# A change to a kernel

A Trainium2 kernel in Tile. Each change is traced through the code before it is run; then its result is given, and at the end why.

## The inputs

The reference program's inputs, by name, type and shape:

~~~text
x: float32 [1, 64, 256, 128]
L0_conv_norm_w: float32 [4, 64]
L0_conv_in_proj_w: float32 [4, 256, 64]
L0_conv_conv_w: float32 [4, 128, 1, 4]
L0_conv_conv_b: float32 [4, 128]
L0_conv_x_proj_w: float32 [4, 36, 128]
L0_conv_dt_proj_w: float32 [4, 128, 4]
L0_conv_dt_proj_b: float32 [4, 128]
L0_conv_A_log: float32 [4, 128, 16]
L0_conv_Dp: float32 [4, 128]
L0_conv_out_proj_w: float32 [4, 64, 128]
L0_conv_tlin_w: float32 [128, 64]
L0_conv_tlin_b: float32 [64]
L0_conv_flin_w: float32 [128, 64]
L0_conv_flin_b: float32 [64]
L1_conv_gln_g: float32 [64]
L1_conv_gln_b: float32 [64]
L1_conv_prelu_a: float32 [1]
L1_conv_W_ih_f: float32 [256, 512, 5]
L1_conv_b_ih_f: float32 [256]
L1_conv_W_hh_f: float32 [256, 64, 1]
L1_conv_b_hh_f: float32 [256]
L1_conv_W_ih_b: float32 [256, 512, 5]
L1_conv_b_ih_b: float32 [256]
L1_conv_W_hh_b: float32 [256, 64, 1]
L1_conv_b_hh_b: float32 [256]
L1_conv_W_proj: float32 [128, 64, 8]
L1_conv_b_proj: float32 [64]
~~~

## The kernel

This version passes the check below.

~~~python
from contextlib import ExitStack
import concourse.bass as bass
import concourse.tile as tile
from concourse import mybir
from concourse._compat import with_exitstack
from concourse.masks import make_identity
F32 = mybir.dt.float32
AF = mybir.ActivationFunctionType
ALU = mybir.AluOpType
AX = mybir.AxisListType
PSUM = bass.MemoryType.PSUM
P = 128
C = 64
T = 256
F = 128
NS = 16
RANK = 4
NTOK = 512
RMS_EPS = 1e-5
GLN_EPS = 1e-8
WIN = 8
NWIN = T // WIN
HID = 64
LF = 61
NQ = 8
FH = F // 2
HALF = T // 2
EDGES = (0, 1, LF - 2, LF - 1)
class Mamba:
    def __init__(self, ctx, tc, d):
        nc = tc.nc
        self.nc, self.tc = nc, tc
        cp = ctx.enter_context(tc.tile_pool(name="m_const", bufs=1))
        self.ident = cp.tile([P, P], F32, name="ident")
        make_identity(nc, self.ident)
        self.sel = cp.tile([P, NS, P], F32, name="sel")
        for k in range(4):
            rows = slice(32 * k, 32 * k + NS)
            nc.vector.tensor_copy(
                self.sel[rows],
                self.ident[rows, rows].unsqueeze(2).to_broadcast([NS, NS, P]),
            )
        self.ones_lo = cp.tile([P, P], F32, name="ones_lo")
        self.ones_hi = cp.tile([P, P], F32, name="ones_hi")
        for t, on, off in (
            (self.ones_lo, slice(0, C), slice(C, P)),
            (self.ones_hi, slice(C, P), slice(0, C)),
        ):
            nc.vector.memset(t[on], 1.0 / C)
            nc.vector.memset(t[off], 0.0)
        self.eps = cp.tile([P, 1], F32, name="eps")
        nc.vector.memset(self.eps, RMS_EPS)
        self.cb = cp.tile([P, 4], F32, name="cb")
        self.dtb = cp.tile([P, 4], F32, name="dtb")
        dp = cp.tile([P, 4], F32, name="dp")
        normw = cp.tile([C, 4], F32, name="normw")
        nc.sync.dma_start(out=self.cb, in_=d["conv_b"])
        nc.sync.dma_start(out=self.dtb, in_=d["dt_b"])
        nc.sync.dma_start(out=dp, in_=d["Dp"])
        nc.sync.dma_start(out=normw, in_=d["norm_w"])
        self.A = cp.tile([P, 4, NS], F32, name="A")
        nc.sync.dma_start(out=self.A, in_=d["A_log"])
        nc.scalar.activation(self.A, self.A, AF.Exp)
        nc.vector.tensor_scalar(self.A, self.A, -1.0, None, ALU.mult)
        self.G1, self.G2, self.Wz, self.Wdt, self.Wbc, self.Dd, self.W2 = ([] for _ in range(7))
        self.W3, self.lin_b = [], []
        with tc.tile_pool(name="m_prep", bufs=2) as pp, tc.tile_pool(
            name="m_prep_ps", bufs=2, space=PSUM
        ) as ps:
            lins = []
            for i, n in enumerate(("tlin", "flin")):
                lin = pp.tile([C, 2, C], F32, name=n, tag=n, bufs=1)
                nc.sync.dma_start(out=lin, in_=d[n + "_w"].rearrange("(h i) o -> i h o", h=2))
                lins.append(lin)
                b = cp.tile([C, 1], F32, name=n + "b", tag=n + "b")
                nc.sync.dma_start(out=b, in_=d[n + "_b"].rearrange("(c o) -> c o", o=1))
                self.lin_b.append(b)
                w3 = cp.tile([P, 2, C], F32, name=f"w3{i}", tag=f"w3{i}")
                nc.vector.memset(w3, 0.0)
                nc.vector.tensor_add(w3[0:C, 0], lin[:, 0], lin[:, 1])
                nc.vector.tensor_add(w3[0:C, 0], w3[0:C, 0], self.ident[0:C, 0:C])
                nc.vector.tensor_copy(w3[C:P, 1], w3[0:C, 0])
                self.W3.append(w3)
            for i in range(4):
                win = pp.tile([C, 2 * P], F32, name="win", tag="win")
                nc.sync.dma_start(out=win, in_=d["in_proj"][i])
                cw = pp.tile([C, 4, P], F32, name="cw", tag="cw")
                nc.sync.dma_start(out=cw, in_=d["conv_w"][i].partition_broadcast(C))
                xpd = pp.tile([RANK, P], F32, name="xpd", tag="xpd")
                nc.sync.dma_start(out=xpd, in_=d["x_proj_dt"][i])
                dtw = pp.tile([RANK, P], F32, name="dtw", tag="dtw")
                nc.sync.dma_start(out=dtw, in_=d["dt_proj"][i])
                xbc = pp.tile([P, 2, NS], F32, name="xbc", tag="xbc")
                nc.sync.dma_start(out=xbc, in_=d["x_proj_bc"][i].rearrange("e (j s) -> e j s", j=2))
                ow = pp.tile([C, P], F32, name="ow", tag="ow")
                nc.sync.dma_start(out=ow, in_=d["out_proj"][i])
                nc.vector.tensor_scalar(win, win, normw[:, i : i + 1], None, ALU.mult)
                wz = cp.tile([C, P], F32, name=f"wz{i}", tag=f"wz{i}")
                nc.vector.tensor_copy(wz, win[:, P : 2 * P])
                self.Wz.append(wz)
                taps = ((3, 2), (1, 0)) if i % 2 == 0 else ((2, 3), (0, 1))
                for j, keep in enumerate((self.G1, self.G2)):
                    g = cp.tile([P, P], F32, name=f"g{j}{i}", tag=f"g{j}{i}")
                    nc.vector.tensor_mul(g[0:C], win[:, 0:P], cw[:, taps[j][0]])
                    nc.vector.tensor_mul(g[C:P], win[:, 0:P], cw[:, taps[j][1]])
                    keep.append(g)
                pw = ps.tile([P, P], F32, name="pw", tag="pw")
                nc.tensor.matmul(pw, lhsT=xpd, rhs=dtw, start=True, stop=True)
                wdt = cp.tile([P, P], F32, name=f"wdt{i}", tag=f"wdt{i}")
                nc.vector.tensor_copy(wdt, pw)
                self.Wdt.append(wdt)
                wbc = cp.tile([P, 4, 32], F32, name=f"wbc{i}", tag=f"wbc{i}")
                nc.vector.memset(wbc, 0.0)
                for k in range(4):
                    nc.vector.tensor_copy(wbc[:, k, 0:NS], xbc[:, k % 2, :])
                self.Wbc.append(wbc.rearrange("p k s -> p (k s)"))
                dd = cp.tile([P, P], F32, name=f"dd{i}", tag=f"dd{i}")
                nc.vector.tensor_scalar(dd, self.ident, dp[:, i : i + 1], None, ALU.mult)
                self.Dd.append(dd)
                po = ps.tile([P, C], F32, name="po", tag="po")
                nc.tensor.matmul(po, lhsT=ow, rhs=lins[i // 2][:, i % 2], start=True, stop=True)
                w2 = cp.tile([P, C], F32, name=f"w2{i}", tag=f"w2{i}")
                nc.vector.tensor_copy(w2, po)
                self.W2.append(w2)
class Stage:
    def __init__(self, ctx, m, stage, L, X):
        nc, tc = m.nc, m.tc
        self.m, self.nc, self.tc = m, nc, tc
        self.stage, self.L, self.X = stage, L, X
        self.nseq = NTOK // L
        self.time = stage == 0
        n = f"s{stage}_"
        self.io = ctx.enter_context(tc.tile_pool(name=n + "io", bufs=2))
        self.wk = ctx.enter_context(tc.tile_pool(name=n + "wk", bufs=2))
        self.st = ctx.enter_context(tc.tile_pool(name=n + "st", bufs=2))
        fixed = ctx.enter_context(tc.tile_pool(name=n + "fixed", bufs=1))
        self.ps_mm = ctx.enter_context(tc.tile_pool(name=n + "mm", bufs=3, space=PSUM))
        self.ps_bc = ctx.enter_context(tc.tile_pool(name=n + "bc", bufs=1, space=PSUM))
        self.ps_y = ctx.enter_context(tc.tile_pool(name=n + "y", bufs=1, space=PSUM))
        self.unp = []
        for k in range(2):
            t = fixed.tile([P, self.nseq, L + 6], F32, name=f"unp{k}", tag=f"unp{k}")
            nc.gpsimd.memset(t, 0.0)
            self.unp.append(t)
        self.dA = []
        for d in range(2):
            row = []
            for k in range(2):
                t = fixed.tile([P, 2, self.nseq, L], F32, name=f"dA{d}{k}", tag=f"dA{d}{k}")
                nc.gpsimd.memset(t, 0.0)
                row.append(t)
            self.dA.append(row)
    def seqs(self, ap):
        return ap.rearrange("p (n l) -> p n l", n=self.nseq)
    def head(self, ch, src):
        nc, m, L, nseq = self.nc, self.m, self.L, self.nseq
        unp = self.unp[ch % 2]
        if self.time:
            u = self.io.tile([C, nseq, L], F32, name="u", tag="u", bufs=3)
            nc.sync.dma_start(out=u, in_=src[:, ch * nseq : (ch + 1) * nseq, :])
            blocks = [(slice(0, C), slice(0, nseq), u, m.ones_lo[0:C])]
        else:
            u = self.io.tile([P, nseq // 2, L], F32, name="u", tag="u", bufs=3)
            rows = slice(ch * nseq // 2, (ch + 1) * nseq // 2)
            nc.gpsimd.tensor_copy(u, self.X[:, rows, :])
            blocks = [
                (slice(0, C), slice(0, nseq // 2), u, m.ones_lo),
                (slice(C, P), slice(nseq // 2, nseq), u, m.ones_hi),
            ]
        sq = self.io.tile(list(u.shape), F32, name="sq", tag="sq")
        nc.gpsimd.tensor_mul(sq, u, u)
        pm = self.ps_mm.tile([P, NTOK], F32, name="pm", tag="mm")
        for _, cols, _, ones in blocks:
            nc.tensor.matmul(self.seqs(pm)[:, cols], lhsT=ones, rhs=sq, start=True, stop=True)
        rs = self.io.tile([P, nseq, L], F32, name="rs", tag="rs")
        nc.scalar.activation(rs, self.seqs(pm), AF.Ln, bias=m.eps)
        nc.scalar.activation(rs, rs, AF.Exp, scale=-0.5)
        for rows, cols, ub, _ in blocks:
            nc.vector.tensor_mul(unp[0:C, cols, 3 : 3 + L], ub[rows], rs[rows, cols])
            nc.vector.tensor_mul(unp[C:P, cols, 4 : 4 + L], ub[rows], rs[rows, cols])
        out = []
        for d in range(2):
            i = 2 * self.stage + d
            first, second = (3, 1) if d == 0 else (4, 6)
            px = self.ps_mm.tile([P, NTOK], F32, name="px", tag="mm")
            nc.tensor.matmul(self.seqs(px), lhsT=m.G1[i], rhs=unp[:, :, first : first + L], start=True, stop=False)
            nc.tensor.matmul(self.seqs(px), lhsT=m.G2[i], rhs=unp[:, :, second : second + L], start=False, stop=True)
            xs = self.wk.tile([P, NTOK], F32, name="xs", tag=f"xs{d}")
            nc.scalar.activation(xs, px, AF.Silu, bias=m.cb[:, i : i + 1])
            pz = self.ps_mm.tile([P, NTOK], F32, name="pz", tag="mm")
            nc.tensor.matmul(self.seqs(pz), lhsT=m.Wz[i], rhs=unp[0:C, :, 3 : 3 + L], start=True, stop=True)
            zs = self.wk.tile([P, NTOK], F32, name="zs", tag=f"zs{d}")
            nc.scalar.activation(zs, pz, AF.Silu)
            out.append((xs, zs))
        for d in range(2):
            i = 2 * self.stage + d
            xs, zs = out[d]
            pv = self.ps_mm.tile([P, NTOK], F32, name="pv", tag="mm")
            nc.tensor.matmul(pv, lhsT=m.Wdt[i], rhs=xs, start=True, stop=True)
            e = self.wk.tile([P, NTOK], F32, name="e", tag="e", bufs=1)
            r = self.wk.tile([P, NTOK], F32, name="r", tag="r", bufs=1)
            lw = self.wk.tile([P, NTOK], F32, name="lw", tag="lw", bufs=1)
            w1 = self.wk.tile([P, NTOK], F32, name="w1", tag="w1", bufs=1)
            nc.scalar.activation(e, pv, AF.Abs, bias=m.dtb[:, i : i + 1])
            nc.scalar.activation(r, pv, AF.Relu, bias=m.dtb[:, i : i + 1])
            nc.scalar.activation(e, e, AF.Exp, scale=-1.0)
            nc.scalar.activation(lw, e, AF.Ln, bias=1.0)
            nc.gpsimd.tensor_scalar(w1, e, 1.0, -1.0, ALU.add, ALU.add)
            nc.gpsimd.tensor_sub(e, e, w1)
            nc.gpsimd.tensor_add(lw, lw, e)
            dt = self.wk.tile([P, NTOK], F32, name="dt", tag=f"dt{d}")
            nc.gpsimd.tensor_add(dt, lw, r)
            dtx = self.wk.tile([P, NTOK], F32, name="dtx", tag=f"dtx{d}")
            nc.gpsimd.tensor_mul(dtx, dt, xs)
            pb = self.ps_mm.tile([P, NTOK], F32, name="pb", tag="mm")
            nc.tensor.matmul(pb, lhsT=m.Wbc[i], rhs=xs, start=True, stop=True)
            bc = self.wk.tile([P, NTOK], F32, name="bc", tag=f"bc{d}")
            nc.scalar.copy(bc, pb)
            out[d] = (xs, zs, dt, dtx, bc)
        return u, out
    def scan(self, d, ins):
        nc, m, L = self.nc, self.m, self.L
        i = 2 * self.stage + d
        xs, zs, dt, dtx, bc = ins
        y = self.ps_y.tile([P, NTOK], F32, name="y", tag="y")
        nc.tensor.matmul(y, lhsT=m.Dd[i], rhs=xs, start=True, stop=False)
        step = slice(None) if d == 0 else slice(None, None, -1)
        live = slice(1, L) if d == 0 else slice(0, L - 1)
        pending = None
        def add_up(g, h):
            for j in range(2):
                last = g == NS // 2 - 1 and j == 1
                nc.tensor.matmul(y, lhsT=m.ident, rhs=h[:, j], start=False, stop=last)
        for g in range(NS // 2):
            bb = self.ps_bc.tile([P, 2, NTOK], F32, name="bb", tag="bb")
            cc = self.ps_bc.tile([P, 2, NTOK], F32, name="cc", tag="cc")
            for k, to in ((0, bb), (1, cc)):
                for j in range(2):
                    rows = slice(64 * j + 32 * k, 64 * j + 32 * k + NS)
                    nc.tensor.matmul(
                        to[:, j], lhsT=m.sel[rows, 2 * g + j], rhs=bc[rows], start=True, stop=True
                    )
            if pending is not None:
                add_up(*pending)
            dA = self.dA[d][g % 2]
            for j in range(2):
                s = 2 * g + j
                nc.scalar.activation(
                    dA[:, j, :, live], self.seqs(dt)[:, :, live], AF.Exp, scale=m.A[:, i, s : s + 1]
                )
            bx = self.st.tile([P, 2, NTOK], F32, name="bx", tag="bx")
            nc.vector.tensor_mul(bx, bb, dtx.unsqueeze(1).to_broadcast([P, 2, NTOK]))
            h = self.st.tile([P, 2, NTOK], F32, name="h", tag="h", bufs=3)
            nc.vector.tensor_tensor_scan(
                h.rearrange("p j n -> p (j n)")[:, step],
                dA.rearrange("p j n l -> p (j n l)")[:, step],
                bx.rearrange("p j n -> p (j n)")[:, step],
                0.0,
                ALU.mult,
                ALU.add,
            )
            nc.vector.tensor_mul(h, h, cc)
            pending = (g, h)
        add_up(*pending)
        yz = self.wk.tile([P, NTOK], F32, name="yz", tag=f"yz{d}", bufs=1)
        nc.vector.tensor_mul(yz, y, zs)
        return yz
    def tail(self, ch, u, yz):
        nc, m, L, nseq = self.nc, self.m, self.L, self.nseq
        i = 2 * self.stage
        w3, bias = m.W3[self.stage], m.lin_b[self.stage]
        po = self.ps_mm.tile([P, NTOK], F32, name="po", tag="mm")
        nc.tensor.matmul(po[0:C], lhsT=m.W2[i], rhs=yz[0], start=True, stop=False)
        nc.tensor.matmul(po[0:C], lhsT=m.W2[i + 1], rhs=yz[1], start=False, stop=False)
        if self.time:
            nc.tensor.matmul(self.seqs(po[0:C]), lhsT=w3[0:C, 0], rhs=u, start=False, stop=True)
            res = po[0:C].rearrange("p (f h t) -> p h t f", f=nseq, h=2)
            for h in range(2):
                nc.scalar.activation(
                    self.X[h * C : (h + 1) * C, :, ch * nseq : (ch + 1) * nseq], res[:, h], AF.Identity, bias=bias
                )
        else:
            n = NTOK // 2
            for h in range(2):
                nc.tensor.matmul(
                    po[0:C, h * n : (h + 1) * n],
                    lhsT=w3[:, h],
                    rhs=u.rearrange("p r f -> p (r f)"),
                    start=False,
                    stop=h == 1,
                )
            res = po[0:C].rearrange("p (h r f q) -> p q r h f", h=2, f=FH, q=2)
            rows = slice(ch * nseq // 2, (ch + 1) * nseq // 2)
            for q in range(2):
                nc.scalar.activation(
                    self.X[q * C : (q + 1) * C, rows, :].rearrange("p r (h f) -> p r h f", h=2),
                    res[:, q],
                    AF.Identity,
                    bias=bias,
                )
    def run(self, src=None, chunks=None):
        nch = chunks or T * F // NTOK
        u, ins = self.head(0, src)
        for ch in range(nch):
            yz = [self.scan(0, ins[0])]
            nxt = self.head(ch + 1, src) if ch + 1 < nch else (None, None)
            yz.append(self.scan(1, ins[1]))
            self.tail(ch, u, yz)
            u, ins = nxt
def group_norm(tc, X, xn, keep, d):
    nc = tc.nc
    N = float(C * T * F)
    per = T * F * C // P
    NB = 8
    with tc.tile_pool(name="gln", bufs=1) as sp, tc.tile_pool(name="gln_ps", bufs=1, space=PSUM) as ps:
        g = sp.tile([P, 1], F32, name="g")
        b = sp.tile([P, 1], F32, name="b")
        for h in range(2):
            nc.sync.dma_start(out=g[h * C : (h + 1) * C], in_=d["gln_g"].rearrange("(c o) -> c o", o=1))
            nc.sync.dma_start(out=b[h * C : (h + 1) * C], in_=d["gln_b"].rearrange("(c o) -> c o", o=1))
        ones = sp.tile([P, P], F32, name="ones")
        nc.vector.memset(ones, 1.0 / N)
        eps = sp.tile([P, 1], F32, name="geps")
        nc.vector.memset(eps, GLN_EPS)
        rowsum = sp.tile([P, HALF], F32, name="rowsum")
        nc.vector.tensor_reduce(rowsum, X, AX.X, ALU.add)
        tot = sp.tile([P, 1], F32, name="tot")
        nc.vector.tensor_reduce(tot, rowsum, AX.X, ALU.add)
        pm = ps.tile([P, 1], F32, name="pmean")
        nc.tensor.matmul(pm, lhsT=ones, rhs=tot, start=True, stop=True)
        mean = sp.tile([P, 1], F32, name="mean")
        nc.vector.tensor_copy(mean, pm)
        neg = sp.tile([P, 1], F32, name="neg")
        nc.vector.tensor_scalar(neg, pm, -1.0, None, ALU.mult)
        Xf = X.rearrange("p r f -> p (r f)")
        xf = xn.rearrange("p r f -> p (r f)")
        parts = sp.tile([P, NB], F32, name="parts")
        w = per // NB
        for k in range(NB):
            nc.scalar.activation(
                xf[:, k * w : (k + 1) * w],
                Xf[:, k * w : (k + 1) * w],
                AF.Square,
                bias=neg,
                accum_out=parts[:, k : k + 1],
            )
        pv = ps.tile([P, NB], F32, name="pvar")
        nc.tensor.matmul(pv, lhsT=ones, rhs=parts, start=True, stop=True)
        var = sp.tile([P, 1], F32, name="var")
        nc.vector.tensor_reduce(var, pv, AX.X, ALU.add)
        nc.scalar.activation(var, var, AF.Sqrt, bias=eps)
        scale = sp.tile([P, 1], F32, name="scale")
        nc.vector.reciprocal(scale, var)
        nc.vector.tensor_mul(scale, scale, g)
        shift = sp.tile([P, 1], F32, name="shift")
        nc.vector.tensor_mul(shift, mean, scale)
        nc.vector.tensor_sub(shift, b, shift)
        for k in range(NB):
            cut = slice(k * w, (k + 1) * w)
            if k % 2:
                nc.scalar.activation(xf[:, cut], Xf[:, cut], AF.Identity, bias=shift, scale=scale)
            else:
                nc.vector.tensor_scalar(xf[:, cut], Xf[:, cut], scale, shift, ALU.mult, ALU.add)
def border_and_taps(tc, xn, acc, gxe, d):
    nc = tc.nc
    with tc.tile_pool(name="taps", bufs=1) as wp, tc.tile_pool(name="taps_ps", bufs=4, space=PSUM) as ps:
        for half, name in ((0, "W_ih_f"), (1, "W_ih_b")):
            own = slice(half * 256, (half + 1) * 256)
            w = []
            for k in range(5):
                t = wp.tile([P, 4, 256], F32, name=f"w{k}", tag=f"w{k}")
                nc.sync.dma_start(out=t, in_=d[name][:, k])
                w.append(t)
            lo = acc[:, :, own]
            hi = wp.tile([P, NQ, 256], F32, name="hi", tag="hi")
            nc.vector.memset(lo, 0.0)
            nc.gpsimd.memset(hi, 0.0)
            def add(eng, to, k):
                eng.tensor_add(to[:, k : k + 4], to[:, k : k + 4], w[k])
            def border(wts, e, qs):
                l = EDGES[e]
                for gate in range(2):
                    pe = ps.tile([P, HALF, 2], F32, name="pe", tag="pe")
                    for q in qs:
                        nc.tensor.matmul(
                            pe,
                            lhsT=wts[:, q, gate * P : (gate + 1) * P],
                            rhs=xn.rearrange("p r (h f) -> p r h f", h=2)[:, :, :, l + q - 2],
                            start=q == qs[0],
                            stop=q == qs[-1],
                        )
                    nc.scalar.copy(gxe[:, 2 * half + gate, :, :, e], pe.rearrange("p r h -> p h r"))
            for k in (0, 1, 2):
                add(nc.vector, lo, k)
            border(lo, 3, range(0, 6))
            for k in (4, 3, 2):
                add(nc.gpsimd, hi, k)
            border(hi, 0, range(2, 8))
            add(nc.vector, lo, 3)
            border(lo, 2, range(0, 7))
            add(nc.gpsimd, hi, 1)
            border(hi, 1, range(1, 8))
            add(nc.vector, lo, 4)
def conv_lstm(ctx, tc, X, ident, d, out, steps):
    nc = tc.nc
    cp = ctx.enter_context(tc.tile_pool(name="l_const", bufs=1))
    xn = cp.tile([P, HALF, F], F32, name="xn")
    acc = cp.tile([P, NQ, 512], F32, name="acc")
    gxe = cp.tile([P, 4, 2, HALF, 4], F32, name="gxe")
    whh = cp.tile([P, 2 * P], F32, name="whh")
    nc.sync.dma_start(out=whh[0:C], in_=d["W_hh_f"])
    nc.sync.dma_start(out=whh[C:P], in_=d["W_hh_b"])
    wpr = cp.tile([P, 4, P], F32, name="wpr")
    nc.sync.dma_start(out=wpr, in_=d["W_proj"])
    bias = cp.tile([P, 4], F32, name="bias")
    bhh = cp.tile([P, 4], F32, name="bhh")
    nc.sync.dma_start(out=bias, in_=d["b_ih"])
    nc.sync.dma_start(out=bhh, in_=d["b_hh"])
    nc.vector.tensor_add(bias, bias, bhh)
    bpr = cp.tile([P, 1], F32, name="bpr")
    for h in range(2):
        nc.sync.dma_start(out=bpr[h * C : (h + 1) * C], in_=d["b_proj"].rearrange("(c o) -> c o", o=1))
    slope = cp.tile([P, 1], F32, name="slope")
    nc.sync.dma_start(out=slope, in_=d["prelu_a"].partition_broadcast(P))
    group_norm(tc, X, xn, cp, d)
    border_and_taps(tc, xn, acc, gxe, d)
    PAD = 3
    hs = []
    for k in range(2):
        t = cp.tile([P, WIN, LF + 2 * PAD], F32, name=f"hs{k}", tag=f"hs{k}")
        nc.gpsimd.memset(t, 0.0)
        hs.append(t)
    wk = ctx.enter_context(tc.tile_pool(name="l_wk", bufs=2))
    ps_g = ctx.enter_context(tc.tile_pool(name="l_g", bufs=6, space=PSUM))
    ps_o = ctx.enter_context(tc.tile_pool(name="l_o", bufs=2, space=PSUM))
    xv = xn.rearrange("p r (h f) -> p r h f", h=2)
    Xv = X.rearrange("p r (h f) -> p r h f", h=2)
    inner = LF - 4
    cells = [None]
    def rows_of(step, flipped):
        half, r0 = divmod(step * WIN, HALF)
        if not flipped:
            return half, slice(r0, r0 + WIN)
        last = HALF - 1 - r0
        stop = last - WIN
        return 1 - half, slice(last, stop if stop >= 0 else None, -1)
    def gates_in(step):
        tiles = []
        for gate in range(4):
            half, rows = rows_of(step, gate >= 2)
            pg = ps_g.tile([P, WIN, LF], F32, name="pg", tag="pg")
            for q in range(NQ):
                nc.tensor.matmul(
                    pg[:, :, 2 : 2 + inner],
                    lhsT=acc[:, q, gate * P : (gate + 1) * P],
                    rhs=xv[:, rows, half, q : q + inner],
                    start=q == 0,
                    stop=False,
                )
            for e in range(2):
                nc.tensor.matmul(
                    pg[:, :, EDGES[2 * e] : EDGES[2 * e] + 2],
                    lhsT=ident,
                    rhs=gxe[:, gate, half, rows, 2 * e : 2 * e + 2],
                    start=False,
                    stop=step == 0 and e == 1,
                )
            tiles.append(pg)
        return tiles
    def body(step, tiles):
        h_old, h_new = hs[(step + 1) % 2], hs[step % 2]
        act = []
        for gate, (pg, fn) in enumerate(zip(tiles, (AF.Sigmoid, AF.Sigmoid, AF.Tanh, AF.Sigmoid))):
            if step:
                rows = slice(0, C) if gate < 2 else slice(C, P)
                nc.tensor.matmul(
                    pg,
                    lhsT=whh[rows, (gate % 2) * P : (gate % 2 + 1) * P],
                    rhs=h_old[rows, :, PAD : PAD + LF],
                    start=False,
                    stop=True,
                )
            a = wk.tile([P, WIN, LF], F32, name="a", tag=f"a{gate}")
            nc.scalar.activation(a, pg, fn, bias=bias[:, gate : gate + 1])
            act.append(a)
        i_t, f_t, g_t, o_t = act
        c = wk.tile([P, WIN, LF], F32, name="c", tag="c")
        if step:
            nc.gpsimd.tensor_mul(f_t, f_t, cells[0])
            nc.vector.tensor_mul(c, i_t, g_t)
            nc.vector.tensor_add(c, c, f_t)
        else:
            nc.vector.tensor_mul(c, i_t, g_t)
        cells[0] = c
        tc_ = wk.tile([P, WIN, LF], F32, name="tanh_c", tag="tanh_c")
        nc.scalar.activation(tc_, c, AF.Tanh)
        nc.vector.tensor_mul(h_new[:, :, PAD : PAD + LF], o_t, tc_)
    def project(step):
        h = hs[step % 2]
        half, rows = rows_of(step, False)
        po = ps_o.tile([P, WIN, FH], F32, name="pproj", tag="pproj")
        for j in range(4):
            nc.tensor.matmul(
                po, lhsT=wpr[:, j], rhs=h[:, :, PAD - j : PAD - j + FH], start=j == 0, stop=j == 3
            )
        v = wk.tile([P, WIN, FH], F32, name="v", tag="v")
        n = wk.tile([P, WIN, FH], F32, name="n", tag="n")
        nc.scalar.activation(v, po, AF.Identity, bias=bpr)
        for _ in range(2):
            nc.vector.tensor_scalar(n, v, 0.0, slope, ALU.min, ALU.mult)
            nc.vector.scalar_tensor_tensor(v, v, 0.0, n, ALU.max, ALU.add)
        y = wk.tile([P, WIN, FH], F32, name="y", tag="y")
        nc.gpsimd.tensor_add(y, v, Xv[:, rows, half, :])
        nc.sync.dma_start(out=out[:, step * WIN : (step + 1) * WIN, :], in_=y)
    tiles = gates_in(0)
    for step in range(steps):
        body(step, tiles)
        if step + 1 < steps:
            tiles = gates_in(step + 1)
        project(step)
@with_exitstack
def tile_kernel(ctx: ExitStack, tc: tile.TileContext, d: dict, out: bass.AP):
    nc = tc.nc
    main = ctx.enter_context(tc.tile_pool(name="main", bufs=1))
    X = main.tile([P, HALF, F], F32, name="X")
    with ExitStack() as layer0:
        m = Mamba(layer0, tc, d)
        for stage, L in ((0, T), (1, F)):
            with ExitStack() as one:
                Stage(one, m, stage, L, X).run(d["x"])
    ident = main.tile([P, P], F32, name="ident1")
    make_identity(nc, ident)
    conv_lstm(ctx, tc, X, ident, d, out, NWIN)
def _layouts(a):
    L0 = {k[8:]: v for k, v in a.items() if k.startswith("L0_conv_")}
    L1 = {k[8:]: v for k, v in a.items() if k.startswith("L1_conv_")}
    def taps(w):
        return w.reshape(256, C, 4, 2, 5).transpose(3, 1, 4, 2, 0).reshape(P, 5, 4, 256)
    def gates(f, b):
        return _np.concatenate([f.reshape(2, P), b.reshape(2, P)]).T
    return {
        "x": a["x"][0].transpose(0, 2, 1),
        "norm_w": L0["norm_w"].T,
        "in_proj": L0["in_proj_w"].transpose(0, 2, 1),
        "conv_w": L0["conv_w"][:, :, 0, :].transpose(0, 2, 1),
        "conv_b": L0["conv_b"].T,
        "x_proj_dt": L0["x_proj_w"][:, :RANK],
        "x_proj_bc": L0["x_proj_w"][:, RANK:].transpose(0, 2, 1),
        "dt_proj": L0["dt_proj_w"].transpose(0, 2, 1),
        "dt_b": L0["dt_proj_b"].T,
        "A_log": L0["A_log"].transpose(1, 0, 2),
        "Dp": L0["Dp"].T,
        "out_proj": L0["out_proj_w"],
        "tlin_w": L0["tlin_w"],
        "tlin_b": L0["tlin_b"],
        "flin_w": L0["flin_w"],
        "flin_b": L0["flin_b"],
        "gln_g": L1["gln_g"],
        "gln_b": L1["gln_b"],
        "prelu_a": L1["prelu_a"],
        "W_ih_f": taps(L1["W_ih_f"]),
        "W_ih_b": taps(L1["W_ih_b"]),
        "b_ih": gates(L1["b_ih_f"], L1["b_ih_b"]),
        "b_hh": gates(L1["b_hh_f"], L1["b_hh_b"]),
        "W_hh_f": L1["W_hh_f"][:, :, 0].T,
        "W_hh_b": L1["W_hh_b"][:, :, 0].T,
        "W_proj": L1["W_proj"].reshape(P, C, 4, 2).transpose(0, 2, 3, 1).reshape(P, 4, P),
        "b_proj": L1["b_proj"],
    }
import numpy as _np
def kernel(**inputs):
    import concourse.bacc as _bacc
    from concourse.bass_utils import run_bass_kernel_spmd as _run
    nc = _bacc.Bacc("TRN2", target_bir_lowering=False, num_devices=1)
    arrays, aps = {}, {}
    for name, v in _layouts({k: _np.asarray(v) for k, v in inputs.items()}).items():
        v = _np.ascontiguousarray(v)
        arrays[f"in_{name}"] = v
        aps[name] = nc.dram_tensor(f"in_{name}", v.shape, mybir.dt.from_np(v.dtype), kind="ExternalInput").ap()
    out = nc.dram_tensor("out", (P, T, FH), F32, kind="ExternalOutput").ap()
    with tile.TileContext(nc) as tc:
        tile_kernel(tc, aps, out)
    r = _run(nc, [arrays], core_ids=[0])
    y = r.results[0]["out"].reshape(2, C, T, FH)
    return _np.ascontiguousarray(y.transpose(1, 2, 3, 0)).reshape(1, C, T, F)
~~~

## The check

Each version is built for the chip and then run in the instruction-level simulator with its race detector on. The run must end, and the outputs must be finite and agree with the reference within bounds. A version can fail by a data race, a semaphore race, a deadlock, NaN or inf, wrong values, a read of memory that it has not written, or a refusal by the build. The simulator fills memory that was never written with NaN and refuses most reads of bytes that still belong to an earlier tile. Tile gives a tile its slot at its first write; tiles of one tag take their slots in the order in which the code first writes them, while other ready work may be reordered; a deadlock over slots is found when the kernel is built. The race detector takes semaphore waits and drains, with what follows from them, as order. Queue order serves between TensorE's matmuls and transposes, except in the row-tile case below; on another engine it does not order a compute instruction's write after an earlier compute instruction's read, whatever the distance. It also counts as data races, when nothing orders them, two engines on one PSUM bank and 32-partition quadrant, reads included; two matmuls from different row tiles of one tiling mode into one bank and quadrant; and two Pool instructions in which different Q7 cores both read or both write the same 16 partitions, the cores being counted from each operand's start partition. A wait on an engine's compute instruction covers its earlier compute instructions. Most reads of SBUF or PSUM bytes last written under another tensor's name are refused, padding included.

## Change 1, to the kernel above

~~~diff
--- before.py
+++ after.py
@@ -5,6 +5,7 @@
 from concourse._compat import with_exitstack
 from concourse.masks import make_identity
 F32 = mybir.dt.float32
+BF16 = mybir.dt.bfloat16
 AF = mybir.ActivationFunctionType
 ALU = mybir.AluOpType
 AX = mybir.AxisListType
@@ -14,6 +15,7 @@
 T = 256
 F = 128
 NS = 16
+NBC = 2 * NS
 RANK = 4
 NTOK = 512
 RMS_EPS = 1e-5
@@ -25,6 +27,7 @@
 NQ = 8
 FH = F // 2
 HALF = T // 2
+EXP_AND_LN = "natural_log_exp_and_others"
 EDGES = (0, 1, LF - 2, LF - 1)
 class Mamba:
     def __init__(self, ctx, tc, d):
@@ -33,12 +36,13 @@
         cp = ctx.enter_context(tc.tile_pool(name="m_const", bufs=1))
         self.ident = cp.tile([P, P], F32, name="ident")
         make_identity(nc, self.ident)
-        self.sel = cp.tile([P, NS, P], F32, name="sel")
-        for k in range(4):
-            rows = slice(32 * k, 32 * k + NS)
+        self.sel = cp.tile([P, NBC, P], BF16, name="sel")
+        nc.vector.memset(self.sel, 0.0)
+        for k in (0, 2, 3):
+            rows = slice(NBC * k, NBC * (k + 1))
             nc.vector.tensor_copy(
                 self.sel[rows],
-                self.ident[rows, rows].unsqueeze(2).to_broadcast([NS, NS, P]),
+                self.ident[rows, rows].unsqueeze(2).to_broadcast([NBC, NBC, P]),
             )
         self.ones_lo = cp.tile([P, P], F32, name="ones_lo")
         self.ones_hi = cp.tile([P, P], F32, name="ones_hi")
@@ -58,6 +62,7 @@
         nc.sync.dma_start(out=self.dtb, in_=d["dt_b"])
         nc.sync.dma_start(out=dp, in_=d["Dp"])
         nc.sync.dma_start(out=normw, in_=d["norm_w"])
+        nc.scalar.preload_act_table_set(EXP_AND_LN)
         self.A = cp.tile([P, 4, NS], F32, name="A")
         nc.sync.dma_start(out=self.A, in_=d["A_log"])
         nc.scalar.activation(self.A, self.A, AF.Exp)
@@ -90,8 +95,8 @@
                 nc.sync.dma_start(out=xpd, in_=d["x_proj_dt"][i])
                 dtw = pp.tile([RANK, P], F32, name="dtw", tag="dtw")
                 nc.sync.dma_start(out=dtw, in_=d["dt_proj"][i])
-                xbc = pp.tile([P, 2, NS], F32, name="xbc", tag="xbc")
-                nc.sync.dma_start(out=xbc, in_=d["x_proj_bc"][i].rearrange("e (j s) -> e j s", j=2))
+                xbc = pp.tile([P, NBC], F32, name="xbc", tag="xbc")
+                nc.sync.dma_start(out=xbc, in_=d["x_proj_bc"][i])
                 ow = pp.tile([C, P], F32, name="ow", tag="ow")
                 nc.sync.dma_start(out=ow, in_=d["out_proj"][i])
                 nc.vector.tensor_scalar(win, win, normw[:, i : i + 1], None, ALU.mult)
@@ -109,10 +114,10 @@
                 wdt = cp.tile([P, P], F32, name=f"wdt{i}", tag=f"wdt{i}")
                 nc.vector.tensor_copy(wdt, pw)
                 self.Wdt.append(wdt)
-                wbc = cp.tile([P, 4, 32], F32, name=f"wbc{i}", tag=f"wbc{i}")
+                wbc = cp.tile([P, 4, NBC], F32, name=f"wbc{i}", tag=f"wbc{i}")
                 nc.vector.memset(wbc, 0.0)
-                for k in range(4):
-                    nc.vector.tensor_copy(wbc[:, k, 0:NS], xbc[:, k % 2, :])
+                for k in (0, 2, 3):
+                    nc.vector.tensor_copy(wbc[:, k], xbc)
                 self.Wbc.append(wbc.rearrange("p k s -> p (k s)"))
                 dd = cp.tile([P, P], F32, name=f"dd{i}", tag=f"dd{i}")
                 nc.vector.tensor_scalar(dd, self.ident, dp[:, i : i + 1], None, ALU.mult)
@@ -192,6 +197,7 @@
             zs = self.wk.tile([P, NTOK], F32, name="zs", tag=f"zs{d}")
             nc.scalar.activation(zs, pz, AF.Silu)
             out.append((xs, zs))
+        nc.scalar.preload_act_table_set(EXP_AND_LN)
         for d in range(2):
             i = 2 * self.stage + d
             xs, zs = out[d]
@@ -212,10 +218,15 @@
             nc.gpsimd.tensor_add(dt, lw, r)
             dtx = self.wk.tile([P, NTOK], F32, name="dtx", tag=f"dtx{d}")
             nc.gpsimd.tensor_mul(dtx, dt, xs)
+            lo, mid = slice(3 * NBC, P), slice(2 * NBC, P)
             pb = self.ps_mm.tile([P, NTOK], F32, name="pb", tag="mm")
             nc.tensor.matmul(pb, lhsT=m.Wbc[i], rhs=xs, start=True, stop=True)
-            bc = self.wk.tile([P, NTOK], F32, name="bc", tag=f"bc{d}")
+            bc = self.wk.tile([P, NTOK], BF16, name="bc", tag=f"bc{d}")
+            rest = self.wk.tile([P, NTOK], F32, name="rest", tag="rest", bufs=1)
             nc.scalar.copy(bc, pb)
+            nc.vector.tensor_sub(rest[mid], pb[mid], bc[mid])
+            nc.gpsimd.tensor_copy(bc[mid], rest[mid])
+            nc.gpsimd.tensor_sub(bc[lo], rest[lo], bc[lo])
             out[d] = (xs, zs, dt, dtx, bc)
         return u, out
     def scan(self, d, ins):
@@ -234,12 +245,9 @@
         for g in range(NS // 2):
             bb = self.ps_bc.tile([P, 2, NTOK], F32, name="bb", tag="bb")
             cc = self.ps_bc.tile([P, 2, NTOK], F32, name="cc", tag="cc")
-            for k, to in ((0, bb), (1, cc)):
+            for k, to in ((0, bb), (NS, cc)):
                 for j in range(2):
-                    rows = slice(64 * j + 32 * k, 64 * j + 32 * k + NS)
-                    nc.tensor.matmul(
-                        to[:, j], lhsT=m.sel[rows, 2 * g + j], rhs=bc[rows], start=True, stop=True
-                    )
+                    nc.tensor.matmul(to[:, j], lhsT=m.sel[:, k + 2 * g + j], rhs=bc, start=True, stop=True)
             if pending is not None:
                 add_up(*pending)
             dA = self.dA[d][g % 2]
~~~

### Trace

1. The hunks, in order.
 - Constants: `BF16`, `NBC = 32`, `EXP_AND_LN`.
 - `sel`: from [128,16,128] fp32 to [128,32,128] bf16. It is zeroed, then filled on partition blocks 0, 2 and 3.
 - `preload_act_table_set` on ScalarE: once in `Mamba`, once per `head`.
 - `xbc`: now flat, [128,32].
 - `wbc`: [128,4,32], blocks 0, 2 and 3 hold all 32 columns, block 1 stays zero.
 - `head`: `bc` becomes bf16; new `rest` (tag `rest`, bufs=1); one VectorE subtract and two Pool instructions, on partitions 64–127 and 96–127.
 - `scan`: the broadcast matmuls contract over all 128 partitions instead of 16.

2. Space. `sel` was 16·128·4 = 8192 B per partition and is 32·128·2 = 8192 B. Four `bc` buffers (two tags, bufs=2) fall from 2048 to 1024 B each, saving 4096 B. `rest` adds 2048 B. The net is smaller. No PSUM pool changes.

3. `sel` contents. For k=0 the rows are 0:32, for k=2 64:96, for k=3 96:128. `self.ident[rows, rows]` is a 32×32 identity, broadcast over 128 columns. So `sel[p, s, :]` is 1 where p mod 32 = s in those blocks. Rows 32:64 are zeros from `nc.vector.memset(self.sel, 0.0)`, hence no NaN. The values 0 and 1 are exact in bf16.

4. `wbc` and `pb`. The columns of `x_proj_bc` are B in 0–15 and C in 16–31, which the old `(j s)` split also assumed. `pb` then holds B,C on partitions 0–31, zeros on 32–63, and B,C again on 64–95 and 96–127.

5. Are the values right?
 - `nc.scalar.copy(bc, pb)` gives hi = bf16(pb) everywhere.
 - `rest[mid] = pb[mid] - bc[mid]` is the remainder on 64–127.
 - `nc.gpsimd.tensor_copy(bc[mid], rest[mid])` makes mid = bf16(remainder) on 64–127.
 - `tensor_sub(bc[lo], rest[lo], bc[lo])` makes the third part on 96–127.
 
 The matmul over 128 rows adds hi + mid + lo in fp32, close to the full fp32 value. In `scan`, g=0 uses slots 0,1 for B and 16,17 for C; g=4 uses 8,9 and 24,25; g=7 uses 14,15 and 30,31. The arithmetic agrees with the reference.

6. Legality. `tensor_sub(rest[mid], pb[mid], bc[mid])` has one PSUM input and one SBUF input, within the PSUM page's limit of one PSUM tensor for VectorE. The Pool instructions touch only SBUF. Both matmul operands are bf16 and the output is fp32, 512 columns, one bank. Starts at 64 and 96 are on quadrant boundaries.

7. Could ScalarE and VectorE meet on the bank of `pb`? The VectorE subtract reads `bc`, which the ScalarE copy writes from `pb`, so the subtract waits for that copy. The next tile in the slot is written only after both readers release it. Nor are unwritten bytes read: `rest` rows 0–63 are never written, and every read is `rest[mid]` or `rest[lo]`.

8. Slots. For d=1, `rest` needs the release after Pool's `tensor_sub(bc[lo], ...)` of d=0. That waits only on the VectorE subtract and the earlier Pool copy, so no cycle forms. `bc` keeps two buffers per tag.

9. Table preload. The printed lines do not show the builder's method. The Trainium skill's page on ScalarE activation LUTs says this named set holds exp and ln, and that cheap functions such as relu and abs sit in every set; it also says a load is placed before any activation that needs one. No data depends on the hint.

10. The two new Pool instructions against each other. Counted from the start partition, the copy at 64 gives core 0 partitions 64–79, core 1 80–95, core 2 96–111, core 3 112–127. The subtract at 96 gives core 0 96–111 and core 1 112–127. Cores 2 and 0 therefore both read and both write 96–111. They also share a true dependency: the subtract reads `bc[lo]`, which the copy wrote. Tile tracks that read after write and makes the wait, which orders this pair.

11. The Pool neighbour before them is `nc.gpsimd.tensor_mul(dtx, dt, xs)`, starting at partition 0: core 4 works on 64–79, core 5 on 80–95, core 6 on 96–111, core 7 on 112–127. The copy `bc[mid] <- rest[mid]` has core 0 on 64–79. Different cores thus read and write the same 16-partition groups. Does anything order the pair? The copy's inputs come along xs → PE `pb` → ScalarE `bc` → VectorE `rest` → Pool. No link reads or writes `dtx` or `dt`, and the reader of `dtx` is the `bx` multiply in `scan`, later. The wait for the slot of `rest` reaches back only to Pool's subtract of the previous d. The tiles differ, so the tracked dependencies give no edge.

12. Does Pool queue order close it? The GPSIMD page says consecutive Pool instructions are no barrier between the Q7 cores: a core starts its share of the next while others still work on the last. So it does not. The check's rule names partitions, and counts two reads as well as two writes, which fits a conflict over the partition group rather than over bytes.

13. The other side has the same gap. After `tensor_sub(bc[lo], ...)` of d=0 (core 0 on 96–111) comes `tensor_scalar(w1, e, ...)` of d=1 (core 6 on 96–111). Its `e` comes from ScalarE, whose reuse of `e` waits for the earlier `tensor_add(lw, lw, e)`, not for the subtract. In the printed passing code every Pool operand starts at partition 0, so core and partition always matched; this change is the first to break that.

14. Weighing. Values, space, slots and PSUM close. What remains is Pool work starting at 64 and 96, beside full-width Pool work with no tracked dependency between them. A builder that adds such waits by itself is not shown, and a rule applied only to shared bytes would be satisfied by step 10; both keep a pass plausible. The forecast is a data race on Pool, first met in the first `head`, between the `dtx` multiply and the `bc[mid]` copy.

Verdict before the run: it fails with a data race (chance of passing: 40 in 100).

### Result

The version passed the check.

## Why change 1 passed

A near version was refused by the build:

~~~text
AssertionError: TensorTensor input 0 (pb_338) accesses 64 partitions starting at partition 32; an SBUF/PSUM operand of a non-DMA instruction must start at partition 0 (up to 128 partitions), 64 (up to 64) or 32 or 96 (up to 32)
  line 588, in kernel: tile_kernel(tc, aps, out)
  line 536, in tile_kernel: Stage(one, m, stage, L, X).run(d["x"])
  line 309, in run: u, ins = self.head(0, src)
  line 225, in head: nc.vector.tensor_sub(rest[mid], pb[mid], bc[mid])
~~~

From that version to this one:

~~~diff
--- before.py
+++ after.py
@@ -37,6 +37,7 @@
         self.ident = cp.tile([P, P], F32, name="ident")
         make_identity(nc, self.ident)
-        self.sel = cp.tile([3 * NBC, NBC, P], BF16, name="sel")
-        for k in range(3):
+        self.sel = cp.tile([P, NBC, P], BF16, name="sel")
+        nc.vector.memset(self.sel, 0.0)
+        for k in (0, 2, 3):
             rows = slice(NBC * k, NBC * (k + 1))
             nc.vector.tensor_copy(
@@ -114,6 +115,7 @@
                 nc.vector.tensor_copy(wdt, pw)
                 self.Wdt.append(wdt)
-                wbc = cp.tile([P, 3, NBC], F32, name=f"wbc{i}", tag=f"wbc{i}")
-                for k in range(3):
+                wbc = cp.tile([P, 4, NBC], F32, name=f"wbc{i}", tag=f"wbc{i}")
+                nc.vector.memset(wbc, 0.0)
+                for k in (0, 2, 3):
                     nc.vector.tensor_copy(wbc[:, k], xbc)
                 self.Wbc.append(wbc.rearrange("p k s -> p (k s)"))
@@ -217,9 +219,9 @@
             dtx = self.wk.tile([P, NTOK], F32, name="dtx", tag=f"dtx{d}")
             nc.gpsimd.tensor_mul(dtx, dt, xs)
-            lo, mid = slice(2 * NBC, 3 * NBC), slice(NBC, 3 * NBC)
-            pb = self.ps_mm.tile([3 * NBC, NTOK], F32, name="pb", tag="mm")
+            lo, mid = slice(3 * NBC, P), slice(2 * NBC, P)
+            pb = self.ps_mm.tile([P, NTOK], F32, name="pb", tag="mm")
             nc.tensor.matmul(pb, lhsT=m.Wbc[i], rhs=xs, start=True, stop=True)
-            bc = self.wk.tile([3 * NBC, NTOK], BF16, name="bc", tag=f"bc{d}")
-            rest = self.wk.tile([3 * NBC, NTOK], F32, name="rest", tag="rest", bufs=1)
+            bc = self.wk.tile([P, NTOK], BF16, name="bc", tag=f"bc{d}")
+            rest = self.wk.tile([P, NTOK], F32, name="rest", tag="rest", bufs=1)
             nc.scalar.copy(bc, pb)
             nc.vector.tensor_sub(rest[mid], pb[mid], bc[mid])
~~~

The place most easily broken is the partition range of the split, `lo, mid = slice(3 * NBC, P), slice(2 * NBC, P)`. Here `mid` is 64 partitions from 64 and `lo` is 32 from 96.

The deciding rule comes from the message: a non-DMA SBUF or PSUM operand may cover up to 64 partitions from 64, but only 32 from 32 or 96. The near version had `slice(NBC, 3 * NBC)`, 64 partitions from 32, and its `nc.vector.tensor_sub(rest[mid], pb[mid], bc[mid])` was refused.

Moving the copies to blocks 0, 2 and 3 leaves block 1 unused. `nc.vector.memset(wbc, 0.0)` makes its `pb` rows zero, and `nc.vector.memset(self.sel, 0.0)` does the same for its selector rows, so the 128-row matmul adds 0·0 there and reads nothing unwritten. Blocks 0, 2 and 3 sum high, middle and low parts.

On Pool, the copy to `bc[mid]` and the subtract on `bc[lo]` share bytes across different cores, and the tracked read after write orders them. The `dtx` multiply and that copy share 16-partition groups but no bytes; the pass shows that this pair was not reported. Whether shared bytes are required or the build adds a wait is not printed. The pass settles nothing about the chip.

The trace in hindsight. Step 14 went wrong. Step 12 read "the same 16 partitions" as "a conflict over the partition group rather than over bytes"; the run reported no such race, which alone does not refute that reading, since whether the build adds a wait is not printed. `nc.gpsimd.tensor_mul(dtx, dt, xs)` and `nc.gpsimd.tensor_copy(bc[mid], rest[mid])` name no common tile. The GPSIMD page's stale-read warning concerns reading partitions another core wrote in the preceding instruction; the copy reads `rest`, written by VectorE. Step 14 saw that a builder may add such waits by itself, yet ranked that second. The core counts in steps 10, 11 and 13 recount correctly, and no printed wait orders the pair; that part stands.

Step 6 closed with an insufficient reason: "Starts at 64 and 96 are on quadrant boundaries." Start 32 is one too, and was refused with 64 partitions. Start and count must be checked together. The zeroed block 1 and the choice `(0, 2, 3)` were a printed hint that 32 had been avoided; steps 3 and 4 noted the zeros without asking why.

To carry over. When a compute operand is moved to a partition slice, check start and length together (64 partitions may start at 64, not at 32) and that any block skipped for this is written with finite values in both matmul operands and zeroed in at least one. For Pool slices with different starts, list the bytes and the 16-partition groups each pair shares, the cores being counted from each operand's start partition, and what orders them, be it a dependency or a wait that the build may add.
